# Slot-tag assignment of the split weight tiles in the setup phase of the attention kernel (K/V/Q/O weight loading, key and value projection)

A Trainium2 kernel in Tile, reviewed for correctness before it was run.

## The reference

~~~python
import numpy as np
import jax
import jax.numpy as jnp
def _softmax(x, axis=-1):
    return jax.nn.softmax(x, axis=axis)
def _gelu(x):
    return jax.nn.gelu(x, approximate=True)
def _silu(x):
    return jax.nn.silu(x)
def _sigmoid(x):
    return jax.nn.sigmoid(x)
def _layernorm(x, axis=-1, eps=1e-05):
    m = jnp.mean(x, axis=axis, keepdims=True)
    v = jnp.var(x, axis=axis, keepdims=True)
    return (x - m) / jnp.sqrt(v + eps)
def _scatter_add(tgt, idx, src, axis=0):
    return tgt.at[idx].add(src)
def _segment_sum(src, seg, n):
    return jax.ops.segment_sum(src, seg, n)
kernel_name = 'mk_cond_resid_d2_seqx_r2_b4e9fa'
def setup_inputs(seed: int=0):
    np.random.seed(seed)
    _w = jnp.asarray
    def _rec_inputs():
        import jax
        import jax.numpy as jnp
        _rk = jax.random.key(seed)
        x = -0.0002928 + 1 * jax.random.normal(jax.random.fold_in(_rk, 1), (8, 512, 512), jnp.float32)
        _lenS = 512 - jax.random.randint(jax.random.fold_in(_rk, 7), (8,), 0, max(1, 512 // 4) + 1, jnp.int32)
        _lenS2 = 512 - jax.random.randint(jax.random.fold_in(_rk, 8), (8,), 0, max(1, 512 // 4) + 1, jnp.int32)
        cond_256 = -0.106481 + 1.03144 * jax.random.normal(jax.random.fold_in(_rk, 12), (8, 128), jnp.float32)
        _validS = jnp.arange(512)[None, :] < _lenS[:, None]
        _validS2 = jnp.arange(512)[None, :] < _lenS2[:, None]
        _causal = jnp.tril(jnp.ones((512, 512), dtype=bool))
        mask_SxS_bk1 = jnp.broadcast_to(_validS[0:1, :], (512, 512))
        return (x, cond_256, mask_SxS_bk1)
    x, cond_256, mask_SxS_bk1 = _rec_inputs()
    def _L0_cond_setup():
        import jax, jax.numpy as jnp
        import numpy as np
        EPS = 1e-06
        key = jax.random.key(seed)
        ks = jax.random.split(key, 8)
        B, S, E, C = (2, 1024, 512, 128)
        x = jax.random.normal(ks[0], (B, S, E), dtype=jnp.float32)
        mask = jnp.triu(jnp.ones((S, S), dtype=bool), k=1)
        conditioning = jax.random.normal(ks[1], (B, C), dtype=jnp.float32)
        sc = 1.0 / np.sqrt(E)
        Wq = jax.random.normal(ks[2], (E, E), dtype=jnp.float32) * sc
        Wk = jax.random.normal(ks[3], (E, E), dtype=jnp.float32) * sc
        Wv = jax.random.normal(ks[4], (E, E), dtype=jnp.float32) * sc
        Wo = jax.random.normal(ks[5], (E, E), dtype=jnp.float32) * sc
        rms_scale = jnp.ones((E,), dtype=jnp.float32)
        Wc = jax.random.normal(ks[6], (2 * E, C), dtype=jnp.float32) * 0.02
        bc = jax.random.normal(ks[7], (2 * E,), dtype=jnp.float32) * 0.02
        return {'x': x, 'mask': mask, 'conditioning': conditioning, 'Wq': Wq, 'Wk': Wk, 'Wv': Wv, 'Wo': Wo, 'rms_scale': rms_scale, 'Wc': Wc, 'bc': bc}
    _L0_cond_all = _L0_cond_setup()
    _L0_cond_in = {k: v for k, v in _L0_cond_all.items() if k in ('Wq', 'Wk', 'Wv', 'Wo', 'rms_scale', 'Wc', 'bc')}
    del _L0_cond_all
    def _L1_cond_setup():
        import jax, jax.numpy as jnp
        import numpy as np
        EPS = 1e-08
        def hamilton(q1, q2):
            w1, x1, y1, z1 = (q1[..., i, :] for i in range(4))
            w2, x2, y2, z2 = (q2[..., i, :] for i in range(4))
            w = w1 * w2 - x1 * x2 - y1 * y2 - z1 * z2
            x = w1 * x2 + x1 * w2 + y1 * z2 - z1 * y2
            y = w1 * y2 - x1 * z2 + y1 * w2 + z1 * x2
            z = w1 * z2 + x1 * y2 - y1 * x2 + z1 * w2
            return jnp.stack([w, x, y, z], axis=-2)
        def _normalize(q):
            return q / jnp.sqrt(jnp.sum(q * q, axis=0, keepdims=True) + EPS)
        key = jax.random.key(seed)
        k1, k2, k3, k4 = jax.random.split(key, 4)
        B, T, d_model = (4, 2048, 512)
        quat_dim = d_model // 4
        x = jax.random.normal(k1, (B, T, d_model), dtype=jnp.float32)
        q_left = jax.random.normal(k2, (4, quat_dim), dtype=jnp.float32)
        q_right = jax.random.normal(k3, (4, quat_dim), dtype=jnp.float32)
        spectral_gate = jax.random.uniform(k4, (1, 1, 1, quat_dim), dtype=jnp.float32)
        return {'x': x, 'q_left': q_left, 'q_right': q_right, 'spectral_gate': spectral_gate}
    _L1_cond_all = _L1_cond_setup()
    _L1_cond_in = {k: v for k, v in _L1_cond_all.items() if k in ('q_right', 'spectral_gate')}
    del _L1_cond_all
    return {'x': x, 'cond_256': cond_256, 'mask_SxS_bk1': mask_SxS_bk1, 'L0_cond_Wq': _L0_cond_in['Wq'], 'L0_cond_Wk': _L0_cond_in['Wk'], 'L0_cond_Wv': _L0_cond_in['Wv'], 'L0_cond_Wo': _L0_cond_in['Wo'], 'L0_cond_rms_scale': _L0_cond_in['rms_scale'], 'L0_cond_Wc': _L0_cond_in['Wc'], 'L0_cond_bc': _L0_cond_in['bc'], 'L1_cond_q_right': _L1_cond_in['q_right'], 'L1_cond_spectral_gate': _L1_cond_in['spectral_gate']}
def reference(x, cond_256, mask_SxS_bk1, L0_cond_Wq, L0_cond_Wk, L0_cond_Wv, L0_cond_Wo, L0_cond_rms_scale, L0_cond_Wc, L0_cond_bc, L1_cond_q_right, L1_cond_spectral_gate):
    import jax
    import jax.numpy as jnp
    def _L0_cond_ref(x, mask, conditioning, Wq, Wk, Wv, Wo, rms_scale, Wc, bc):
        import jax, jax.numpy as jnp
        import numpy as np
        EPS = 1e-06
        B, S, E = x.shape
        H = 16
        D = E // H
        scale = D ** (-0.5)
        def proj(W):
            return (x @ W.T).reshape(B, S, H, D).transpose(0, 2, 1, 3)
        q, k, v = (proj(Wq), proj(Wk), proj(Wv))
        scores = jnp.einsum('bhsd,bhtd->bhst', q, k) * scale
        scores = jnp.where(mask[None, None, :, :], -jnp.inf, scores)
        attn = jax.nn.softmax(scores, axis=-1)
        out = jnp.einsum('bhst,bhtd->bhsd', attn, v)
        out = out.transpose(0, 2, 1, 3).reshape(B, S, E)
        out = out @ Wo.T
        rms = jnp.sqrt(jnp.mean(out * out, axis=-1, keepdims=True) + EPS)
        xn = out / rms * rms_scale
        mod = jax.nn.silu(conditioning) @ Wc.T + bc
        shift, sc = jnp.split(mod, 2, axis=-1)
        xn = xn * (1.0 + sc[:, None, :]) + shift[:, None, :]
        return xn
    def _L1_cond_ref(x, q_left, q_right, spectral_gate):
        import jax, jax.numpy as jnp
        import numpy as np
        EPS = 1e-08
        def hamilton(q1, q2):
            w1, x1, y1, z1 = (q1[..., i, :] for i in range(4))
            w2, x2, y2, z2 = (q2[..., i, :] for i in range(4))
            w = w1 * w2 - x1 * x2 - y1 * y2 - z1 * z2
            x = w1 * x2 + x1 * w2 + y1 * z2 - z1 * y2
            y = w1 * y2 - x1 * z2 + y1 * w2 + z1 * x2
            z = w1 * z2 + x1 * y2 - y1 * x2 + z1 * w2
            return jnp.stack([w, x, y, z], axis=-2)
        def _normalize(q):
            return q / jnp.sqrt(jnp.sum(q * q, axis=0, keepdims=True) + EPS)
        B, T, d_model = x.shape
        quat_dim = d_model // 4
        x_quat = x.reshape(B, T, 4, quat_dim)
        x_spectral = jnp.fft.fft(x_quat, axis=1)
        x_filtered = jnp.fft.ifft(x_spectral * spectral_gate, axis=1).real.astype(x.dtype)
        q_left_n = _normalize(q_left)
        q_right_n = _normalize(q_right)
        conj_sign = jnp.array([1.0, -1.0, -1.0, -1.0], dtype=x.dtype)[:, None]
        q_right_conj = q_right_n * conj_sign
        x_right = hamilton(x_filtered, q_right_conj)
        x_rotated = hamilton(q_left_n, x_right)
        return x_rotated.reshape(B, T, d_model)
    x = x + _L0_cond_ref(x, mask_SxS_bk1, cond_256, L0_cond_Wq, L0_cond_Wk, L0_cond_Wv, L0_cond_Wo, L0_cond_rms_scale, L0_cond_Wc, L0_cond_bc)
    x = x + _L1_cond_ref(x, cond_256, L1_cond_q_right, L1_cond_spectral_gate)
    return x
_drawn_inputs = setup_inputs
def setup_inputs(seed=0):
    import zlib
    import numpy as np
    out = dict(_drawn_inputs(seed))
    spreads = {'L0_cond_rms_scale': (1.0, 0.2)}
    factors = {'L0_cond_bc': 2.863}
    for name, (base, spread) in spreads.items():
        noise = np.random.default_rng([zlib.crc32(name.encode()), seed]).standard_normal(out[name].shape)
        drawn = base * np.exp(spread * noise) if base else spread * noise
        out[name] = jnp.asarray(drawn.astype(out[name].dtype))
    for name, factor in factors.items():
        out[name] = (out[name] * factor).astype(out[name].dtype)
    return out
~~~

## The kernel before

This version deadlocked:

~~~text
DeadlockException: Deadlock detected!
Tile xres0_2_1821 (needed by I-1822, InstDMACopy from kernel.py::402) is waiting for a slot of tag 'xres' of pool 'sb' (bufs=2); all of that tag's slots are held by xres0_0_1772, xres0_1_1781.
Tile vh3_204 (needed by I-206, InstTensorCopy from kernel.py::204) is waiting for a slot of tag 'a' of pool 'sb' (bufs=14); all of that tag's slots are held by kh0_126, kh1_132, kh2_138, kh3_144, kl0_127, kl1_133, kl2_139, kl3_145, vh0_186, vh1_192, vh2_198, vl0_187, vl1_193, vl2_199.
Tile pv02_338 (needed by I-339, InstMatmult from kernel.py::246) is waiting for a slot of tag 'pp' of pool 'ps' (bufs=2); all of that tag's slots are held by pv00_306, pv01_322.
Tile xraw0_2_733 (needed by I-734, InstDMACopy from kernel.py::282) is waiting for a slot of tag 'raw' of pool 'sb' (bufs=3); all of that tag's slots are held by raw_v3_202, xraw0_0_721, xraw0_1_727.
If the tiles on a line above must be live at the same time, raise bufs= for their tag or give some of them another tag.
  line 580, in kernel: with tile.TileContext(nc, schedule_with_timeline_sim=True) as tc:
~~~

~~~python
from contextlib import ExitStack
import concourse.bass as bass
import concourse.tile as tile
from concourse import mybir
from concourse._compat import with_exitstack
F32 = mybir.dt.float32
FR = mybir.dt.float32r
I32 = mybir.dt.int32
U8 = mybir.dt.uint8
AF = mybir.ActivationFunctionType
ALU = mybir.AluOpType
AX = mybir.AxisListType
PSUM = bass.MemoryType.PSUM
DRAM = bass.MemoryType.DRAM
B, S, E, P = 8, 512, 512, 128
H, D = 16, 32
NC = E // P
KL = 128
K0 = S - KL
SCALE = D ** -0.5
NEG = -1.0e30
def f32(ap):
    return ap.bitcast(F32)
def small_constants(nc, new, sb, ps, params, wb, mod, nm):
    cond, rms, wc, bc, qr, gate = params
    condT = sb.tile([P, B], F32, name="condT")
    nc.sync.dma_start(condT, cond)
    wcT = new("qh", "wcT", F32, (P, 2 * E))
    nc.sync.dma_start(wcT, wc)
    bcT = sb.tile([P, 8], F32, name="bcT")
    nc.sync.dma_start(bcT, bc)
    rmsT = sb.tile([P, NC], F32, name="rmsT")
    nc.sync.dma_start(rmsT, rms)
    qrT = sb.tile([P, 4], F32, name="qrT")
    nc.sync.dma_start(qrT, qr)
    gateT = sb.tile([P, 1], F32, name="gateT")
    nc.sync.dma_start(gateT, gate)
    sl = sb.tile([P, B], F32, name="sl")
    nc.scalar.activation(sl, condT, AF.Exp, scale=-1.0)
    nc.vector.tensor_scalar_add(sl, sl, 1.0)
    nc.vector.reciprocal(sl, sl)
    nc.vector.tensor_mul(sl, sl, condT)
    pm = ps.tile([P, 8, B], F32, name="pm", tag="pp")
    for j in range(8):
        nc.tensor.matmul(pm[:, j, :], wcT[:, j * P:(j + 1) * P], sl, start=True, stop=True)
    nc.vector.tensor_tensor(mod, pm, bcT.unsqueeze(2).to_broadcast([P, 8, B]), ALU.add)
    nc.vector.tensor_scalar(wb, mod[:, 4:8, :], -1.0, -1.0, ALU.mult, ALU.add)
    nc.vector.tensor_tensor(wb, wb, rmsT.unsqueeze(2).to_broadcast([P, NC, B]), ALU.mult)
    sq = sb.tile([P, B], F32, name="sqq")
    nn = sb.tile([P, 2], F32, name="nn")
    nc.vector.tensor_mul(sq, condT, condT)
    nc.vector.tensor_reduce(nn[:, 0:1], sq, AX.X, ALU.add)
    sq2 = sb.tile([P, 4], F32, name="sq2")
    nc.vector.tensor_mul(sq2, qrT, qrT)
    nc.vector.tensor_reduce(nn[:, 1:2], sq2, AX.X, ALU.add)
    nc.vector.tensor_scalar_add(nn, nn, 1.0e-8)
    rn = sb.tile([P, 2], F32, name="rn")
    tn = sb.tile([P, 2], F32, name="tn")
    nc.scalar.activation(rn, nn, AF.Ln)
    nc.scalar.activation(rn, rn, AF.Exp, scale=-0.5)
    for _ in range(2):
        nc.vector.tensor_mul(tn, rn, rn)
        nc.vector.tensor_mul(tn, tn, nn)
        nc.vector.tensor_scalar(tn, tn, -0.5, 1.5, ALU.mult, ALU.add)
        nc.vector.tensor_mul(rn, rn, tn)
    ql = sb.tile([P, 2, 4], F32, name="ql4")
    qq = sb.tile([P, 2, 4], F32, name="qr4")
    nc.vector.tensor_scalar(ql[:, 0, :], condT[:, 0:4], rn[:, 0:1], None, ALU.mult)
    nc.vector.tensor_scalar(ql[:, 1, :], ql[:, 0, :], -1.0, None, ALU.mult)
    nc.vector.tensor_scalar(qq[:, 0, :], qrT, rn[:, 1:2], None, ALU.mult)
    nc.vector.tensor_scalar(qq[:, 0, :], qq[:, 0, :], gateT, None, ALU.mult)
    nc.vector.tensor_scalar(qq[:, 1, :], qq[:, 0, :], -1.0, None, ALU.mult)
    left = [[(0, 0), (1, 1), (2, 1), (3, 1)], [(1, 0), (0, 0), (3, 1), (2, 0)],
            [(2, 0), (3, 0), (0, 0), (1, 1)], [(3, 0), (2, 1), (1, 0), (0, 0)]]
    right = [[(0, 0), (1, 0), (2, 0), (3, 0)], [(1, 1), (0, 0), (3, 1), (2, 0)],
             [(2, 1), (3, 0), (0, 0), (1, 1)], [(3, 1), (2, 1), (1, 0), (0, 0)]]
    lm = sb.tile([P, 4, 4], F32, name="lm")
    rm = sb.tile([P, 4, 4], F32, name="rm")
    for i in range(4):
        for j in range(4):
            c, s = left[i][j]
            nc.vector.tensor_copy(lm[:, i, j:j + 1], ql[:, s, c:c + 1])
            c, s = right[i][j]
            nc.vector.tensor_copy(rm[:, i, j:j + 1], qq[:, s, c:c + 1])
    tm = sb.tile([P, 4, 4], F32, name="tm")
    for k in range(4):
        dst = nm if k == 0 else tm
        nc.vector.tensor_tensor(dst, lm[:, :, k:k + 1].to_broadcast([P, 4, 4]),
                                rm[:, k:k + 1, :].to_broadcast([P, 4, 4]), ALU.mult)
        if k:
            nc.vector.tensor_add(nm, nm, tm)
    for i in range(4):
        nc.vector.tensor_scalar_add(nm[:, i, i:i + 1], nm[:, i, i:i + 1], 1.0)
@with_exitstack
def tile_kernel(ctx, tc, xT, xk, cond, mask, wq, wk, wv, wo, rms, wc, bc, qr, gate, cst, hot, yT):
    nc = tc.nc
    nc.scalar.preload_act_table_set("natural_log_exp_and_others")
    cs = ctx.enter_context(tc.tile_pool(name="cs", bufs=1))
    fi = cs.tile([1, 1], I32, name="fi")
    ident = cs.tile([P, P], F32, name="ident")
    ones = cs.tile([P, P], F32, name="ones")
    nc.vector.memset(ones, 1.0)
    eps = cs.tile([P, 1], F32, name="eps")
    nc.vector.memset(eps, 1.0e-6)
    wb = cs.tile([P, NC, B], F32, name="wb")
    mod = cs.tile([P, 8, B], F32, name="mod")
    nm = cs.tile([P, 4, 4], F32, name="nm")
    shared = (ident, ones, eps, wb, mod, nm)
    params = (cond, rms, wc, bc, qr, gate)
    narrow_path(tc, xT, xk, mask, wq, wk, wv, wo, cst, hot, params, yT, shared, fi)
    wide = nc.values_load(fi[0:1, 0:1], min_val=0, max_val=1 << 26)
    with tc.If(wide > 0):
        wide_path(tc, xT, mask, wq, wk, wv, wo, yT, shared)
def read_mask(nc, new, sb, ps, mask, cst, ident, ones, fi, sel, deadb):
    iota = new("v", "iota", F32, (P, P + 1))
    m0 = new("mt", "m0", U8)
    mc = sb.tile([P, 1], U8, name="mc")
    nc.sync.dma_start(m0, mask[0:1, :].to_broadcast([P, S]))
    nc.sync.dma_start(mc, mask[0:1, K0:S].rearrange("o t -> t o"))
    nc.sync.dma_start(iota, cst[:, P:2 * P + 1])
    nc.sync.dma_start(ident, cst[:, 0:P])
    m0f = new("nw2", "m0f")
    nc.vector.tensor_copy(m0f[:, K0:S], m0[:, K0:S])
    nc.vector.tensor_copy(deadb, m0f[:, K0:S])
    livec = sb.tile([P, 1], F32, name="livec")
    nc.vector.tensor_copy(livec, mc)
    fl = sb.tile([P, 4], F32, name="fl")
    nc.vector.tensor_reduce(fl[:, 2:3], deadb, AX.X, ALU.min)
    nc.vector.tensor_scalar(deadb, deadb, fl[:, 2:3], None, ALU.subtract)
    nc.vector.tensor_scalar(livec, livec, fl[:, 2:3], -1.0, ALU.subtract, ALU.mult)
    nc.vector.tensor_scalar(livec, livec, 1.0, None, ALU.add)
    lv = new("nw", "lv", F32, (P, KL))
    nc.vector.tensor_scalar(lv, deadb, -1.0, 1.0, ALU.mult, ALU.add)
    nc.vector.tensor_mul(lv, lv, iota[:, 0:P])
    nc.vector.tensor_reduce(fl[:, 3:4], lv, AX.X, ALU.max)
    oh = sb.tile([P, 1], F32, name="oh")
    nc.vector.tensor_mul(oh, livec, iota[:, P:P + 1])
    nc.vector.tensor_tensor(oh, oh, fl[:, 3:4], ALU.is_equal)
    nc.vector.tensor_scalar(sel, ident, livec, None, ALU.mult)
    nc.vector.scalar_tensor_tensor(sel, deadb, oh, sel, ALU.mult, ALU.add)
    def flag():
        mk = new("nw2", "mk", U8, (P, NC, S))
        nc.sync.dma_start(mk, mask.rearrange("(c p) t -> p c t", p=P))
        nc.vector.tensor_copy(m0f[:, 0:K0], m0[:, 0:K0])
        nc.vector.tensor_reduce(fl[:, 1:2], m0f[:, 0:K0], AX.X, ALU.add)
        nc.vector.tensor_scalar(fl[:, 2:3], fl[:, 2:3], float(K0), None, ALU.add)
        nc.vector.tensor_tensor(fl[:, 2:3], fl[:, 2:3], fl[:, 1:2], ALU.subtract)
        for c in range(NC):
            df = new("nw", f"df{c}")
            nc.vector.tensor_tensor(df, mk[:, c, :], m0, ALU.not_equal)
            nc.vector.tensor_reduce(fl[:, 0:1], df, AX.X, ALU.add)
            nc.vector.tensor_add(fl[:, 2:3], fl[:, 2:3], fl[:, 0:1])
        pf = ps.tile([1, 1], F32, name="pf", tag="pp")
        nc.tensor.matmul(pf, fl[:, 2:3], ones[:, 0:1], start=True, stop=True)
        nc.vector.tensor_copy(fi, pf)
    return flag
def finish_rstd(nc, ps, ssq, v, r, ones, eps, eng):
    pss = ps.tile([P, S], F32, name="pss", tag="pp")
    nc.tensor.matmul(pss, ones, ssq, start=True, stop=True)
    nc.scalar.activation(v, pss, AF.Identity, bias=eps, scale=1.0 / E)
    nc.scalar.activation(r, v, AF.Ln)
    nc.scalar.activation(r, r, AF.Exp, scale=-0.5)
    eng.tensor_tensor(v, v, r, ALU.mult)
    eng.tensor_tensor(v, v, r, ALU.mult)
    eng.tensor_scalar(v, v, -0.5, 1.5, ALU.mult, ALU.add)
    eng.tensor_tensor(r, r, v, ALU.mult)
def finish_x1(nc, o, r, x, b, c, wb, mod):
    nc.vector.tensor_tensor(o, o, r, ALU.mult)
    nc.scalar.activation(o, o, AF.Identity, bias=mod[:, c, b:b + 1], scale=wb[:, c, b:b + 1])
    nc.gpsimd.tensor_tensor(o, o, x, ALU.add)
def finish_y(nc, y, x1, b, i, nm, yT):
    nc.scalar.activation(y, x1[0], AF.Copy, scale=nm[:, i, 0:1])
    for j in range(1, NC):
        nc.vector.scalar_tensor_tensor(y, x1[j], nm[:, i, j:j + 1], y, ALU.mult, ALU.add)
    nc.sync.dma_start(yT[b, :, i, :], y)
def narrow_path(tc, xT, xk, mask, wq, wk, wv, wo, cst, hot, params, yT, shared, fi):
    nc = tc.nc
    ident, ones, eps, wb, mod, nm = shared
    with ExitStack() as ctx:
        keep = ctx.enter_context(tc.tile_pool(name="keep", bufs=1))
        sb = ctx.enter_context(tc.tile_pool(name="sb", bufs=1))
        dr = ctx.enter_context(tc.tile_pool(name="dr", bufs=1, space=DRAM))
        ps = ctx.enter_context(tc.tile_pool(name="ps", bufs=2, space=PSUM))
        BUFS = {"raw": 3, "a": 14, "wq": 16, "qh": 2, "ql": 1, "xh": 6, "xl": 6, "o": 8, "p": 6, "y": 2,
                "nw": 2, "nw2": 2, "v": 2, "xres": 2, "mt": 1, "mx": 2, "ss": 1, "rstd": 1}
        def new(tag, name, dt=F32, shape=(P, S)):
            return sb.tile(list(shape), dt, name=name, tag=tag, bufs=BUFS[tag])
        qst = [keep.tile([P, 4, 2, S], FR, name=f"qst{i}") for i in range(2)]
        kst = [keep.tile([P, 4, 2, KL], FR, name=f"kst{i}") for i in range(2)]
        kbd = [keep.tile([P, 2, 4, KL], FR, name=f"kbd{i}") for i in range(2)]
        sel = keep.tile([P, P], F32, name="sel")
        deadb = keep.tile([P, KL], F32, name="deadb")
        kd = [dr.tile([B, NC, P, KL], F32, name=f"kd{i}") for i in range(2)]
        vd = dr.tile([B, P, E], F32, name="vd")
        split = {}
        flag = read_mask(nc, new, keep, ps, mask, cst, ident, ones, fi, sel, deadb)
        def load_split(key, w, tag, engs):
            split[key] = ([], [])
            for c in range(NC):
                raw = new("raw", f"raw_{key}{c}")
                nc.sync.dma_start(raw, w[:, c, :])
                h = new(tag, f"{key}h{c}", FR)
                l = new(tag, f"{key}l{c}", FR)
                nc.scalar.copy(h, raw)
                engs[c % len(engs)].tensor_tensor(l, raw, f32(h), ALU.subtract)
                split[key][0].append(h)
                split[key][1].append(l)
        GB = 4
        xr = {}
        xks = {}
        def load_xk(g):
            for i in range(GB):
                xr[g, i] = new("o", f"xr{g}{i}")
                nc.sync.dma_start(xr[g, i], xk[g * GB + i])
        def gather(g):
            for e in range(NC):
                h = new("xh", f"xkh{g}{e}", FR, (P, GB, KL))
                l = new("xl", f"xkl{g}{e}", FR, (P, GB, KL))
                pg = ps.tile([P, GB, KL], F32, name=f"pg{g}{e}", tag="pp")
                for i in range(GB):
                    nc.tensor.matmul(pg[:, i, :], xr[g, i][:, e * P:(e + 1) * P], sel, start=True, stop=True)
                nc.scalar.copy(h, pg)
                nc.vector.tensor_tensor(l, pg, f32(h), ALU.subtract)
                xks[g, e] = (h, l)
        def passes(key, x, e):
            (h, l), (xh, xl) = (split[key][0][e], split[key][1][e]), x
            return (h, xh), (l, xh), (h, xl)
        def keys_of(g):
            for c in range(NC):
                pk = ps.tile([P, GB, KL], F32, name=f"pk{g}{c}", tag="pm" if c % 2 else "ps")
                for e in range(NC):
                    for n, (w, x) in enumerate(passes("k", xks[g, e], e)):
                        nc.tensor.matmul(pk, w[:, c * P:(c + 1) * P], x,
                                         start=(e == 0 and n == 0), stop=(e == NC - 1 and n == 2))
                kh = new("p", f"kh{g}{c}", FR, (P, GB, KL))
                kl = new("p", f"kl{g}{c}", FR, (P, GB, KL))
                nc.scalar.copy(kh, pk)
                nc.vector.tensor_tensor(kl, pk, f32(kh), ALU.subtract)
                for n, t in enumerate((kh, kl)):
                    nc.sync.dma_start(kd[n][g * GB:(g + 1) * GB, c].rearrange("b p t -> p b t"), f32(t))
        def values_of(g):
            for i in range(GB):
                pv = ps.tile([P, E], F32, name=f"pv{g}{i}", tag="pp")
                for e in range(NC):
                    for n, (w, x) in enumerate(passes("v", xks[g, e], e)):
                        nc.tensor.matmul(pv, x[:, i, :], w,
                                         start=(e == 0 and n == 0), stop=(e == NC - 1 and n == 2))
                vs = new("y", f"vs{g}{i}")
                nc.scalar.copy(vs, pv)
                nc.sync.dma_start(vd[g * GB + i], vs)
        load_xk(0)
        load_split("k", wk, "a", [nc.gpsimd, nc.vector])
        gather(0)
        load_split("v", wv, "a", [nc.gpsimd, nc.vector])
        load_xk(1)
        keys_of(0)
        hotf = new("qh", "hotf", F32, (8, 8 * KL))
        hotr = new("qh", "hotr", FR, (8, 8 * KL))
        biasr = new("rstd", "biasr", FR, (1, KL))
        nc.sync.dma_start(hotf, hot)
        nc.scalar.copy(hotr, hotf)
        nc.scalar.activation(biasr, deadb[0:1, :], AF.Copy, scale=NEG)
        for i in range(2):
            nc.vector.memset(f32(qst[i][96:128]), 1.0)
            nc.gpsimd.memset(f32(kbd[i]), 0.0)
            nc.sync.dma_start(f32(kst[i][96:104]).rearrange("p h c k -> p (h c k)"), f32(hotr))
            nc.sync.dma_start(f32(kst[i][104:105]).rearrange("p h c k -> p (h c) k"),
                              f32(biasr).unsqueeze(1).to_broadcast([1, 8, KL]))
        values_of(0)
        gather(1)
        keys_of(1)
        values_of(1)
        load_split("q", wq, "wq", [nc.gpsimd, nc.vector])
        flag()
        small_constants(nc, new, keep, ps, params, wb, mod, nm)
        load_split("o", wo, "wq", [nc.gpsimd, nc.vector])
        NS = B * NC
        x_split, q_pair, q_max, p_of, v_of, a_of, o_of, ssum, x_res, rs = {}, {}, {}, {}, {}, {}, {}, {}, {}, {}
        po_of = {}
        def split_x(b, e):
            raw = new("raw", f"xraw{b}_{e}")
            nc.sync.dma_start(raw, xT[b, :, e, :])
            h = new("xh", f"xh{b}_{e}", FR)
            l = new("xl", f"xl{b}_{e}", FR)
            nc.scalar.copy(h, raw)
            nc.gpsimd.tensor_tensor(l, raw, f32(h), ALU.subtract)
            x_split[b, e] = (h, l)
        def load_keys(p):
            b, c0, i = p // 2, 2 * (p % 2), p % 2
            for n, src in enumerate((0, 0, 1)):
                for cc in range(2):
                    nc.sync.dma_start(f32(kst[i][32 * n:32 * n + 32, :, cc, :]),
                                      kd[src][b, c0 + cc].rearrange("(h d) t -> d h t", d=D))
        def load_diagonals(p):
            b, c0, i = p // 2, 2 * (p % 2), p % 2
            for h in range(4):
                nc.sync.dma_start(f32(kbd[i][32 * h:32 * h + 32, :, h, :]),
                                  kd[0][b, c0:c0 + 2, 32 * h:32 * h + 32, :].rearrange("c d t -> d c t"))
        def load_values(b):
            v_of[b] = new("v", f"v{b}")
            nc.sync.dma_start(v_of[b], vd[b])
        def q_ops(g):
            b, c = divmod(g, NC)
            p, cc = divmod(g, 2)
            if cc == 0:
                q_pair[p] = (new("qh", f"qh{p}", FR, (P, 2, S)), new("ql", f"ql{p}", FR, (P, 2, S)))
            pq = ps.tile([P, S], F32, name=f"pq{g}", tag="pp")
            def mm(e, n):
                w, x = passes("q", x_split[b, e], e)[n]
                nc.tensor.matmul(pq, w[:, c * P:(c + 1) * P], x,
                                 start=(e == 0 and n == 0), stop=(e == NC - 1 and n == 2))
            def end():
                qh, ql = q_pair[p]
                nc.scalar.copy(qh[:, cc, :], pq)
                nc.vector.tensor_tensor(ql[:, cc, :], pq, f32(qh[:, cc, :]), ALU.subtract)
            return [lambda e=e, n=n: mm(e, n) for e in range(NC) for n in range(3)] + [end]
        def stack_q(p):
            qh, ql = q_pair[p]
            for n, t in enumerate((qh, ql, qh)):
                for h in range(4):
                    nc.sync.dma_start(f32(qst[p % 2][32 * n:32 * n + 32, h, :, :]), f32(t[32 * h:32 * h + 32, :, :]))
        def max_ops(g):
            p, cc = divmod(g, 2)
            if cc == 0:
                q_max[p] = new("mx", f"mx{p}", F32, (P, NC, 4, 2))
            mx = q_max[p]
            def one(sc):
                pm = ps.tile([P, 4, KL], F32, name=f"pm{g}_{sc}", tag="pm")
                nc.tensor.matmul(pm, q_pair[p][0][:, cc, sc * P:(sc + 1) * P], kbd[p % 2][:, cc, :, :],
                                 start=True, stop=True)
                nc.vector.tensor_reduce(mx[:, sc, :, cc], pm, AX.X, ALU.max)
            return [lambda sc=sc: one(sc) for sc in range(NC)]
        def stack_max(p):
            mx = q_max[p]
            pt = ps.tile([8, S], F32, name=f"pt{p}", tag="pm")
            for sc in range(NC):
                nc.tensor.transpose(pt[:, sc * P:(sc + 1) * P], mx[:, sc].rearrange("p h c -> p (h c)"), ident)
            mt = new("mt", f"mt{p}", FR, (8, S))
            nc.scalar.copy(mt, pt)
            nc.sync.dma_start(f32(qst[p % 2][96:104]).rearrange("p h c s -> p (h c) s"),
                              f32(mt).unsqueeze(1).to_broadcast([8, 8, S]))
        def st_ops(g):
            p, cc = divmod(g, 2)
            p_of[g] = []
            def one(h):
                pst = ps.tile([P, S], F32, name=f"pst{g}_{h}", tag="ps")
                nc.tensor.matmul(pst, kst[p % 2][0:105, h, cc, :], qst[p % 2][0:105, h, cc, :],
                                 start=True, stop=True)
                pr = new("p", f"p{g}_{h}")
                nc.scalar.activation(pr, pst, AF.Exp, scale=SCALE)
                p_of[g].append(pr)
            return [lambda h=h: one(h) for h in range(4)]
        def av(g):
            b, c = divmod(g, NC)
            pav = ps.tile([P, S], F32, name=f"pav{g}", tag="pav", bufs=1)
            psm = ps.tile([P, S], F32, name=f"psm{g}", tag="psm", bufs=1)
            for h in range(4):
                nc.tensor.matmul(psm[32 * h:32 * h + 32, :], ones[:, 0:32], p_of[g][h], start=True, stop=True,
                                 tile_position=(0, 32 * h))
            for h in range(4):
                nc.tensor.matmul(pav[32 * h:32 * h + 32, :], v_of[b][:, c * P + 32 * h:c * P + 32 * h + 32],
                                 p_of[g][h], start=True, stop=True, tile_position=(0, 32 * h))
            r = new("nw", f"r{g}")
            t = new("nw2", f"t{g}")
            nc.scalar.activation(r, psm, AF.Ln)
            nc.scalar.activation(r, r, AF.Exp, scale=-1.0)
            nc.vector.tensor_tensor(t, psm, r, ALU.mult)
            nc.vector.scalar_tensor_tensor(r, t, 2.0, r, ALU.subtract, ALU.mult)
            nc.vector.tensor_tensor(t, pav, r, ALU.mult)
            ah = new("a", f"ah{g}", FR)
            al = new("a", f"al{g}", FR)
            nc.gpsimd.tensor_scalar(ah, t, 1.0, 0.0, ALU.mult, ALU.add)
            nc.gpsimd.tensor_tensor(al, t, f32(ah), ALU.subtract)
            a_of[g] = (ah, al)
        def wo_mm(b, oc, e, n):
            if (b, oc) not in po_of:
                tag = "pp" if b < B - 1 or oc > 1 else "pm"
                po_of[b, oc] = ps.tile([P, S], F32, name=f"po{b}_{oc}", tag=tag)
            w, a = passes("o", a_of[b * NC + e], e)[n]
            nc.tensor.matmul(po_of[b, oc], w[:, oc * P:(oc + 1) * P], a,
                             start=(e == 0 and n == 0), stop=(e == NC - 1 and n == 2))
        def wo_end(b, oc):
            po = po_of[b, oc]
            o = o_of[b, oc] = new("o", f"o{b}_{oc}")
            nc.scalar.copy(o, po)
            if oc == 0:
                ssum[b] = new("ss", f"ss{b}")
                nc.scalar.activation(ssum[b], po, AF.Square)
            else:
                q = new("nw", f"sq{b}_{oc}")
                nc.scalar.activation(q, po, AF.Square)
                nc.gpsimd.tensor_tensor(ssum[b], ssum[b], q, ALU.add)
        def wo_ops(b, oc):
            return ([lambda e=e, n=n: wo_mm(b, oc, e, n) for e in range(NC) for n in range(3)]
                    + [lambda: wo_end(b, oc)])
        def rstd_of(b):
            rs[b] = new("rstd", f"rstd{b}")
            finish_rstd(nc, ps, ssum[b], new("nw", f"v{b}"), rs[b], ones, eps,
                        nc.gpsimd if b < B - 1 else nc.vector)
        def load_res(b, c):
            x_res[b, c] = new("xres", f"xres{b}_{c}")
            nc.sync.dma_start(x_res[b, c], xT[b, :, c, :])
        def x1(b, c):
            finish_x1(nc, o_of[b, c], rs[b], x_res[b, c], b, c, wb, mod)
        def y_out(b, i):
            finish_y(nc, new("y", f"y{b}_{i}"), [o_of[b, c] for c in range(NC)], b, i, nm, yT)
        def spread(streams):
            at = []
            for k, (ops, lo, hi) in enumerate(streams):
                for n, op in enumerate(ops):
                    at.append((lo + (hi - lo) * (n + 0.5) / len(ops), k, n, op))
            for _, _, _, op in sorted(at, key=lambda t: t[:3]):
                op()
        def at_batch(g, lag):
            b, i = divmod(g - lag, NC)
            return (b, i) if 0 <= b < B else (None, i)
        for e in range(NC):
            split_x(0, e)
        for g in range(-4, NS + 12):
            st = []
            pr, odd = divmod(g, 2)
            b, i = at_batch(g, 0)
            if 0 <= g - 1 < NS:
                st.append(([lambda: av(g - 1)], 0.0, 0.1))
            if not odd and 0 <= pr + 2 < NS // 2:
                st.append(([lambda: load_diagonals(pr + 2)], 0.0, 0.05))
            if not odd and 0 <= pr + 1 < NS // 2:
                st.append(([lambda: load_keys(pr + 1)], 0.0, 0.05))
            if odd and 0 <= pr + 1 < NS // 2:
                st.append(([lambda: stack_max(pr + 1)], 0.0, 0.1))
            if 0 <= g + 4 < NS:
                st.append((q_ops(g + 4), 0.05, 0.6))
            b, i = at_batch(g, -5)
            if b is not None and i == 0 and b > 0:
                st.append(([lambda e=e: split_x(b, e) for e in range(NC)], 0.0, 0.7))
            b2, i = at_batch(g, -1)
            if b2 is not None and i == 0:
                st.append(([lambda: load_values(b2)], 0.5, 0.6))
            if odd and 0 <= pr + 2 < NS // 2:
                st.append(([lambda: stack_q(pr + 2)], 1.0, 1.0))
            if 0 <= g < NS:
                st.append((st_ops(g), 0.05, 0.95))
            if 0 <= g + 3 < NS:
                st.append((max_ops(g + 3), 0.1, 1.0))
            b3, i3 = at_batch(g, 5)
            if b3 is not None:
                st.append((wo_ops(b3, i3), 0.4, 1.0))
            b4, i4 = at_batch(g, 9)
            if b4 is not None:
                ops = {0: [lambda: load_res(b4, 0), lambda: load_res(b4, 1), lambda: rstd_of(b4),
                           lambda: x1(b4, 0), lambda: load_res(b4, 2), lambda: x1(b4, 1), lambda: load_res(b4, 3)],
                       1: [lambda: x1(b4, 2), lambda: x1(b4, 3), lambda: y_out(b4, 0)],
                       2: [lambda: y_out(b4, 1), lambda: y_out(b4, 2)],
                       3: [lambda: y_out(b4, 3)]}[i4]
                st.append((ops, 0.0, 0.9))
            spread(st)
def wide_path(tc, xT, mask, wq, wk, wv, wo, yT, shared):
    nc = tc.nc
    ident, ones, eps, wb, mod, nm = shared
    with ExitStack() as ctx:
        sb = ctx.enter_context(tc.tile_pool(name="wsb", bufs=1))
        ps = ctx.enter_context(tc.tile_pool(name="wps", bufs=2, space=PSUM))
        w = {}
        for key, src in (("q", wq), ("k", wk), ("v", wv), ("o", wo)):
            w[key] = sb.tile([P, NC, E], F32, name=f"w_{key}")
            nc.sync.dma_start(w[key], src)
        mk = sb.tile([P, NC, S], U8, name="wmk")
        nc.sync.dma_start(mk, mask.rearrange("(c p) t -> p c t", p=P))
        mb = sb.tile([P, NC, S], F32, name="wmb")
        nc.vector.tensor_copy(mb, mk)
        nc.vector.tensor_scalar(mb, mb, NEG, None, ALU.mult)
        for b in range(B):
            x = sb.tile([P, NC, S], F32, name=f"wx{b}", tag="wx")
            nc.sync.dma_start(x, xT[b])
            qk = {}
            for key in ("q", "k"):
                t = qk[key] = sb.tile([P, NC, S], F32, name=f"w{key}T{b}", tag=f"w{key}T")
                for c in range(NC):
                    pp = ps.tile([P, S], F32, name=f"wp{key}{b}{c}", tag="pp")
                    for e in range(NC):
                        nc.tensor.matmul(pp, w[key][:, e, c * P:(c + 1) * P], x[:, e, :],
                                         start=(e == 0), stop=(e == NC - 1))
                    nc.scalar.copy(t[:, c, :], pp)
            v = sb.tile([P, NC, E], F32, name=f"wv{b}", tag="wvv")
            for c in range(NC):
                pp = ps.tile([P, E], F32, name=f"wpv{b}{c}", tag="pp")
                for e in range(NC):
                    nc.tensor.matmul(pp, x[:, e, c * P:(c + 1) * P], w["v"][:, e, :],
                                     start=(e == 0), stop=(e == NC - 1))
                nc.scalar.copy(v[:, c, :], pp)
            a = sb.tile([P, NC, S], F32, name=f"wa{b}", tag="wa")
            for h in range(H):
                c, r0 = h // 4, 32 * (h % 4)
                pt = sb.tile([P, NC, S], F32, name=f"wpt{b}{h}", tag="wpt", bufs=2)
                for sc in range(NC):
                    pss = ps.tile([P, S], F32, name=f"wps{b}{h}{sc}", tag="pm")
                    nc.tensor.matmul(pss, qk["q"][r0:r0 + 32, c, sc * P:(sc + 1) * P], qk["k"][r0:r0 + 32, c, :],
                                     start=True, stop=True, tile_position=(r0, 0))
                    s = sb.tile([P, S], F32, name=f"ws{b}{h}{sc}", tag="ws", bufs=2)
                    nc.vector.scalar_tensor_tensor(s, pss, SCALE, mb[:, sc, :], ALU.mult, ALU.add)
                    st = sb.tile([P, 3], F32, name=f"wst{b}{h}{sc}", tag="wst", bufs=2)
                    nc.vector.tensor_reduce(st[:, 0:1], s, AX.X, ALU.max)
                    nc.vector.tensor_scalar(st[:, 1:2], st[:, 0:1], 0.1 * NEG, -1.0, ALU.max, ALU.mult)
                    nc.scalar.activation(s, s, AF.Exp, bias=st[:, 1:2])
                    nc.vector.tensor_reduce(st[:, 2:3], s, AX.X, ALU.add)
                    nc.vector.reciprocal(st[:, 2:3], st[:, 2:3])
                    nc.vector.tensor_scalar(s, s, st[:, 2:3], -1.0, ALU.mult, ALU.mult)
                    ptr = ps.tile([P, NC, P], F32, name=f"wptr{b}{h}{sc}", tag="ps")
                    for kc in range(NC):
                        nc.tensor.transpose(ptr[:, kc, :], s[:, kc * P:(kc + 1) * P], ident)
                    nc.scalar.copy(pt[:, :, sc * P:(sc + 1) * P], ptr)
                pav = ps.tile([32, S], F32, name=f"wpav{b}{h}", tag="pav", bufs=1)
                for kc in range(NC):
                    nc.tensor.matmul(pav, v[:, kc, 32 * h:32 * h + 32], pt[:, kc, :],
                                     start=(kc == 0), stop=(kc == NC - 1))
                ah = sb.tile([32, S], F32, name=f"wah{b}{h}", tag="wah", bufs=2)
                nc.scalar.copy(ah, pav)
                nc.sync.dma_start(a[r0:r0 + 32, c, :], ah)
            ss = sb.tile([P, S], F32, name=f"wss{b}", tag="wss")
            os = []
            for oc in range(NC):
                pp = ps.tile([P, S], F32, name=f"wpo{b}{oc}", tag="pp")
                for e in range(NC):
                    nc.tensor.matmul(pp, w["o"][:, e, oc * P:(oc + 1) * P], a[:, e, :],
                                     start=(e == 0), stop=(e == NC - 1))
                o = sb.tile([P, S], F32, name=f"wo{b}{oc}", tag="wo", bufs=4)
                nc.scalar.copy(o, pp)
                os.append(o)
                if oc == 0:
                    nc.scalar.activation(ss, o, AF.Square)
                else:
                    q = sb.tile([P, S], F32, name=f"wsq{b}{oc}", tag="wsq")
                    nc.scalar.activation(q, o, AF.Square)
                    nc.vector.tensor_add(ss, ss, q)
            v = sb.tile([P, S], F32, name=f"wms{b}", tag="wsq")
            r = sb.tile([P, S], F32, name=f"wr{b}", tag="wr")
            finish_rstd(nc, ps, ss, v, r, ones, eps, nc.vector)
            for c in range(NC):
                finish_x1(nc, os[c], r, x[:, c, :], b, c, wb, mod)
            for i in range(NC):
                finish_y(nc, sb.tile([P, S], F32, name=f"wy{b}{i}", tag="wy", bufs=2), os, b, i, nm, yT)
def kernel(x, cond_256, mask_SxS_bk1, L0_cond_Wq, L0_cond_Wk, L0_cond_Wv, L0_cond_Wo, L0_cond_rms_scale,
           L0_cond_Wc, L0_cond_bc, L1_cond_q_right, L1_cond_spectral_gate):
    import numpy as np
    import concourse.bacc as bacc
    from concourse.bass_utils import run_bass_kernel_spmd
    def lay(w):
        return np.asarray(w).T.reshape(NC, P, E).transpose(1, 0, 2)
    x = np.asarray(x)
    cst = np.zeros((P, 2 * P + 1), np.float32)
    cst[:, 0:P] = np.eye(P)
    cst[:, P:2 * P] = np.arange(1, P + 1)
    cst[:, 2 * P] = np.arange(1, P + 1)
    hot = np.zeros((8, 8, KL), np.float32)
    hot[np.arange(8), np.arange(8)] = -1.0
    host = {
        "xT": x.transpose(0, 2, 1).reshape(B, NC, P, S).transpose(0, 2, 1, 3),
        "xk": x[:, K0:, :],
        "cond": np.asarray(cond_256).T,
        "mask": np.asarray(mask_SxS_bk1),
        "wq": lay(L0_cond_Wq),
        "wk": lay(L0_cond_Wk),
        "wv": lay(L0_cond_Wv),
        "wo": lay(L0_cond_Wo),
        "rms": np.asarray(L0_cond_rms_scale).reshape(NC, P).T,
        "wc": np.asarray(L0_cond_Wc).T,
        "bc": np.asarray(L0_cond_bc).reshape(8, P).T,
        "qr": np.asarray(L1_cond_q_right).T,
        "gate": np.asarray(L1_cond_spectral_gate).reshape(1, P).T,
        "cst": cst,
        "hot": hot.reshape(8, 8 * KL),
    }
    nc = bacc.Bacc("TRN2", target_bir_lowering=False, num_devices=1)
    arrays, args = {}, []
    for name, a in host.items():
        a = np.ascontiguousarray(a)
        arrays[f"in_{name}"] = a
        args.append(nc.dram_tensor(f"in_{name}", a.shape, mybir.dt.from_np(a.dtype), kind="ExternalInput").ap())
    args.append(nc.dram_tensor("out_y", (B, P, NC, S), F32, kind="ExternalOutput").ap())
    with tile.TileContext(nc, schedule_with_timeline_sim=True) as tc:
        tile_kernel(tc, *args)
    r = run_bass_kernel_spmd(nc, [arrays], core_ids=[0])
    y = np.asarray(r.results[0]["out_y"])
    return y.transpose(0, 3, 2, 1).reshape(B, S, E)
~~~

## The change

The kernel splits each of the float32 K, V, Q and O weight matrices into a high and a low float32r half and keeps the halves in rotating SBUF slots. It projects keys and values for the last 128 positions in two groups of four batches, then runs a software-pipelined loop over 32 (batch, chunk) steps. The change places the V weight halves under tag `wq` (16 slots), which is otherwise idle until the Q and O weights arrive, so tag `a` (14 slots) holds only the K halves during setup. The V halves are finished with after the second value group, and the O weights then take over their slots.

~~~diff
--- before.py
+++ after.py
@@ -250,9 +250,9 @@
                 nc.sync.dma_start(vd[g * GB + i], vs)
         load_xk(0)
         load_split("k", wk, "a", [nc.gpsimd, nc.vector])
         gather(0)
-        load_split("v", wv, "a", [nc.gpsimd, nc.vector])
+        load_split("v", wv, "wq", [nc.gpsimd, nc.vector])
         load_xk(1)
         keys_of(0)
         hotf = new("qh", "hotf", F32, (8, 8 * KL))
         hotr = new("qh", "hotr", FR, (8, 8 * KL))
~~~

## The check

The check is the build for the chip, then a run in the instruction-level simulator with its race detector on. The run must end, and the outputs must be finite and agree with the reference within bounds. The ways it can end:

A. it passes
B. a data race: two accesses to the same memory (SBUF, PSUM or DRAM) that nothing orders, a PSUM bank conflict among them
C. a semaphore race: a wait that different increments can meet, or an increment or clear that is not ordered with a wait and can change what the wait sees
D. deadlock or hang: instructions wait on each other for ever, whether the build finds the cycle, the simulator stops, or the run times out
E. NaN or inf turns up in an output or on the way
F. wrong values: finite, but they differ from the reference by more than the check allows
G. a read of memory that was never written or still holds another tile's data, or an access out of bounds
H. the build refuses the kernel: no space, an operand or instruction that the hardware rules do not allow, or a check of the builder such as low-precision accumulation
I. the chip stops the program with an error

## The review, before the run

**Old cycle.** K took 8 slots of `a` and V wanted 8 more, 16 against 14. `vh3` waited for a K release, which needs `keys_of(1)`. That needs `gather(1)`, whose `xkh12` needs an `xh` slot freed by `values_of(0)`, which reads `vh3`. With V in `wq`, this edge is gone.

**Tag `wq`, 16 slots.** First writes run V (8), Q (8), O (8). Q fills the free half. O waits for V, whose last reader is `values_of(1)`, earlier in the code. While O waits it may hold all three `raw` slots and stall `xraw0_*`, but `values_of(1)` needs nothing from `raw`. Shape and dtype match the tag.

**Method for other cycles.** In straight code, if every tile's predecessor in its slot has its last access earlier in code order, no cycle over slots can form. Each tag was checked this way.

- `xh`/`xl` (6): `gather(1)` follows `values_of(0)`. In the loop, `split_x(b+1, 2)` falls at 0.44 of its step and the e=0 reads of `q_ops` end at 0.16. Part 3 falls at 0.61 against 0.28. Safe.
- `o` (8): eight `xr`, then two batches of four. `y_out(b,3)` is at step 4b+12 and `o{b+2}_0` at 4b+13. Safe.
- `p` (6): `av(g-1)` at 0.05 precedes the first `pst` at 0.16. Safe.
- `qh` (2): `hotf`, `hotr`, `wcT`, then the pairs; `qh{p}` ends at step 2p-2 and `qh{p+2}` starts at 2p. `ql` (1) is drained by `stack_q` before the next pair. Safe.
- `mt`, `nw2`: `m0` and `m0f` live until `flag()`, before the loop. Safe.
- `nw`, `ss`, `rstd`, `xres`, `v`, `mx`, `y`, `raw`: each reuse follows the last access. Safe.
- PSUM: `pp` 2 + `pm` 2 + `ps` 2 + `pav` 1 + `psm` 1 = 8 banks, all that the Trainium skill's PSUM page gives. At step 4b+9, `pq` and `pss` share `pp`; `pss` is emitted at 0.32 and `po` begins past 0.4. Safe.

**Least trusted place: tag `a` in the loop.** Seven pairs fit. At step 8, `av(7)` asks for an eighth pair at 0.05, while `a_of[0]` is read until the e=0 passes of `wo_ops(0, 3)`, after 0.4 of the same step. Code order is therefore broken once per batch. Those matmuls need `a_of[0]`, the O weights and a `pp` slot. None depends on `ah7`, on the `t7` it keeps alive, or on a tile queued behind it: `ah8` and `t9` belong to steps 9 and 10. The scheduler can run the matmuls first, so there is no cycle.

**Fixed buffers.** `qst`, `kst` and `kbd` alternate by pair. `stack_q(p)` at 1.0 of step 2p-3 follows the last `st_ops` of pair p-2, which ends by 0.95. `load_keys(p)` is at 2p-2 and `load_diagonals(p)` at 2p-4, after the last `max_ops` of p-2 at 2p-6. Tile orders these overlaps, and those on DRAM tiles `kd` and `vd`.

**Uninitialised reads.** The score matmul reads rows 0:105. Rows 0:96 come from DMA, 96:104 from `hotr` and `mt`, and 104 from `biasr` and the memset of ones. `kbd` is zeroed first. `mx` is full before `stack_max`.

**Space.** Pool `sb` totals about 156.25 KiB per partition, `keep` about 49 and `cs` about 1, plus small tiles: roughly 207.5 KiB. The Trainium skill's SBUF page gives about 208 usable. This is tight, but the edit changes no slot count or tag size, and the earlier build had already placed tiles from `sb`.

**Numerics.** The sign flip in `r` (−1/sum) is cancelled by `wb` = −(1+sc)·rms. Dead keys get −1e30 and duplicate a live key, so the maximum stays a live one. Three split passes preserve precision. `fi` is zero for a uniform mask with a live tail, so the wide path is skipped.

Chances: A 82%, B 2%, C 1%, D 7%, E 1%, F 3%, G 1%, H 2%, I 1%.

Forecast: A.

## The result

The version passed the check.

## Why

**What the two runs decide.** They differ in one line, the tag passed to `load_split("v", ...)`. The earlier build stopped with a slot deadlock and this version passed. Taking the V halves out of tag `a` therefore removed the fault.

**The old cycle.** The holders of `a` were `kh0`–`kh3`, `kl0`–`kl3`, `vh0`–`vh2` and `vl0`–`vl2`, all written before `vh3`. The waiter `vh3` is first written in `load_split("v", ...)`. The K halves are last read in `keys_of(1)`, later in the code, and the V halves later still, in `values_of(1)`. So `vh3` waited for work placed after it.

That work needed `vh3`. Every `pv` of `values_of(0)` accumulates through e = 3, so `pv00` and `pv01` stayed open in both `pp` slots and `pv02` waited. The tiles of `gather(1)`, named `pg`, also use `pp` and are first written after `pv02` and `pv03`. Hence `gather(1)` could not begin, nor could `keys_of(1)`.

The other two lines are downstream. `raw_v3` could not be released without `vh3`, and the copies that read `xraw0_0` and `xraw0_1` write `xh` tiles that come after those of `gather(1)`. `xres0_2` comes after `x1(0, 0)`, the last reader of `xres0_0`, and that never ran.

**Tag `wq` now.** It has 16 slots. V takes 8 and Q takes 8, so Q needs no release. The O halves come next and need V's slots, last read in `values_of(1)`, which stands before `load_split("o", wo, "wq", ...)`. `values_of(1)` takes nothing from `raw` or from O, so the wait ends. In the loop only Q and O remain, exactly 16. A V half that was still read inside the loop would leave O short of slots (not run).

**Tag `a` in the loop.** This is the narrowest place. Fourteen slots hold seven pairs. At step g = 8, `av(7)` is placed at 0.05 and asks for the eighth pair. `a_of[0]` is read until `wo_ops(0, 3)`, whose third e = 0 pass falls at 0.4 + 0.6·2.5/13 = 0.515 of that step. The waiter again stands before the holder's last reader.

Here the readers do not need the waiter:
- They use `a_of[0]`, O weights and `po0_3`.
- `po0_3` needs a `pp` slot, freed by `wo_end(0, 2)` of step 7 or by the end of `q_ops(12)`; neither reads `ah7`.
- `r7` (tag `nw`) and `pav7` are last read in forming `t7`, before `ah7`.
- `t8` takes the other `nw2` slot, and `t9` is the first tile of that tag that must wait for `t7`.

The pattern recurs at step 4b+8 for b = 0 to 6. The pass shows that the build found an order. With fewer pairs the same step would lean on more reordering (not run).

**Contents and space.** The simulator's race detector was on, so, on the path that ran, reuse of `wq`, `qst`, `kst` and `kbd` was ordered, as were the writes and reads of `kd`. The slot sizes did not change, and they fitted.

**Numerics.** `r` becomes −1/sum in `scalar_tensor_tensor(r, t, 2.0, r, ALU.subtract, ALU.mult)`. `wb` carries the second minus sign. The output check confirms the sign, and the three-pass products to within its bounds.

**Not settled.** The result does not report which branch of `tc.If(wide > 0)` ran. By the code `fi` is zero for a row-uniform mask whose first 384 keys are all masked and whose last 128 hold a live key. The generated mask always meets all but the last condition, and meets that unless its drawn length is 512, so the values of `wide_path` were probably not exercised. The margin to the check's bounds is not shown.

## On a chip

The Trainium skill's page "ScalarE: Activation LUTs" gives `exp` a measured error of up to 165 ULP on trn2 for inputs in [1, 2), and 187 ULP computed from the tables over [-10, 10]. The softmax numerator `nc.scalar.activation(pr, pst, AF.Exp, scale=SCALE)` has no refinement step, unlike the reciprocal and the rstd. How close the float32r split products come on silicon rests on nothing shown; no chip run is shown.

## The review in hindsight

The forecast was right. The deciding steps were two: counting V (8), Q (8) and O (8) through the 16 slots of `wq` with V's last reader before O in the code, and testing the one place where code order is broken, `av(7)` against `wo_ops(0, 3)`. It asked there whether the readers depend on the waiter, instead of stopping at the count of seven pairs.

The account of the old cycle is true but incomplete: "whose `xkh12` needs an `xh` slot freed by `values_of(0)`". That edge exists in the code and closes a cycle, but the build stops earlier. The tool's line on `pv02` shows both `pp` slots held by `pv00` and `pv01`, and `pg10` is also a `pp` tile, first written after `pv02`. So `gather(1)` stalls at its first tile. A reader who followed the review alone might enlarge `xh` and leave the deadlock in place (not run). The forecast was unaffected, since moving V breaks both routes.

A smaller gap is that the loop argument says the matmuls need "a `pp` slot" without following who frees it. The answer, `wo_end(0, 2)` or the end of `q_ops(12)`, is free of `ah7`. The review's condition for `fi` also leaves out that the first 384 keys must all be masked.

## What to carry to other kernels

When a tag is short of slots, list its tiles in first-write order with each one's last reader, and see whether a tag that is idle in that phase can take a group whose readers finish before that tag's own later tiles. In a slot deadlock message, sort the lines into those whose waiter precedes the holder's last reader in the code, those through which that reader in turn waits (here the line on `pv02`), and those that are merely stalled behind them. A waiter that precedes the holder's last reader is not yet a deadlock: check whether that reader depends on the waiter, through data, through any tag queue including PSUM, or through an order fixed otherwise, such as a manual schedule, a barrier or a control-flow block scheduled as one unit.
